# A change to a kernel

A Trainium2 kernel in raw Bass. Each change is traced through the code before it is run; then its result is given, and at the end why.

## The inputs

From the reference program:

~~~python
kernel_name = 'mk_cond_resid_d4_seqx_r8_9d1346'
~~~

The reference program's inputs, by name, type and shape:

~~~text
x: float32 [16, 128, 256]
cond_2048: float32 [16, 256]
L0_cond_W_emb: float32 [256, 512]
L0_cond_b_emb: float32 [512]
L0_cond_g_norm: float32 [256]
L0_cond_W_qkv: float32 [256, 768]
L0_cond_g_q: float32 [16]
L0_cond_g_k: float32 [16]
L0_cond_W_out: float32 [256, 256]
L1_cond_coupling: float32 [256, 256]
L1_cond_bias: float32 [256]
L2_cond_ada_w: float32 [256, 1536]
L2_cond_ada_b: float32 [1536]
L2_cond_qkv_w: float32 [256, 6144]
L2_cond_qkv_b: float32 [6144]
L2_cond_out_w: float32 [2048, 256]
L2_cond_out_b: float32 [256]
L2_cond_ffn_w1: float32 [256, 1024]
L2_cond_ffn_b1: float32 [1024]
L2_cond_ffn_w2: float32 [1024, 256]
L2_cond_ffn_b2: float32 [256]
L3_cond_W_ih: float32 [256, 768]
L3_cond_W_hh: float32 [256, 768]
L3_cond_b_ih: float32 [768]
L3_cond_b_hh: float32 [768]
~~~

## The kernel

This version passes the check below. Parts that the changes do not touch are left out, as marked.

~~~python
from contextlib import ExitStack
import numpy as np
import concourse.bass as bass
from concourse import mybir
F32 = mybir.dt.float32
F32R = mybir.dt.float32r
F16 = mybir.dt.float16
ACT = mybir.ActivationFunctionType
ALU = mybir.AluOpType
AX_X = mybir.AxisListType.X
MUL, ADD, SUB = ALU.mult, ALU.add, ALU.subtract
P = 128
B, T, D = 16, 128, 256
C = D // P
TOK = B * T
NB = TOK // 512
BB = B // NB
H0, D0 = 16, 16
H2, D2 = 16, 128
FF = 4 * D
DT, EPSILON, ALPHA, BETA, CLAMP = 0.01, 0.08, 0.7, 0.8, 20.0
# ... lines 22 to 25 left out
HS = 64.0
EARLY = 3
AHEAD = 3
# ... lines 29 to 34 stand in the diff
    def __init__(self, eng, sem):
        self.eng, self.sem, self.n = eng, sem, 0
    def __call__(self, ins):
        ins.then_inc(self.sem, 1)
        self.n += 1
        return self.n
    def wait(self, n):
        self.eng.wait_ge(self.sem, n)
def prepare(nc, ctx, a, g):
    sb = lambda name, shape, dt=F32: ctx.enter_context(nc.sbuf_tensor(name, shape, dt))
    sem = lambda name: ctx.enter_context(nc.semaphore(name))
    cond = sb("cond", [B, D])
    rows = sb("rows", [V_ROWS, P])
    x_tok = sb("x_tok", [P, B, D])
    xn_tok = sb("xn_tok", [P, B, D])
    square = sb("square", [P, 2, D])
# ... lines 51 to 53 left out
    w_emb = sb("w_emb", [P, C, 2 * D])
    coup = sb("coup", [P, C, D])
# ... lines 56 to 60 left out
    coup_n = sb("coup_n", [P, C * D])
    gain = sb("gain", [P, C, B])
    d_x = [sem(f"d_x{n}") for n in range(NB)]
# ... lines 64 to 67 left out
    act_chain = sem("act_chain")
    dve_chain = sem("dve_chain")
    rstd_ready = sem("rstd_ready")
# ... lines 71 to 77 stand in the diff
    with nc.Block() as block:
        @block.sync
        def _(sp):
            sp.dma_start(cond[:, :], a["cond_2048"]).then_inc(d_cond, 16)
            for n in range(NB):
                bs = slice(BB * n, BB * n + BB)
                sp.dma_start(x_tok[:, bs, :], x_in[:, bs, :]).then_inc(d_x[n], 16)
            by_chunk = lambda w: w.rearrange("(c p) n -> p c n", p=P)
            sp.dma_start(w_emb[:, :, :], by_chunk(a["L0_cond_W_emb"])).then_inc(d_emb, 16)
# ... lines 87 to 93 stand in the diff
            G = nc.gpsimd
            made(G.memset(g.ident[:, :], 0.0))
            made(G.memset(g.mean_w[:, :], 1.0 / D))
            n = made(G.memset(g.block_w[:, :], 1.0 / D0))
            made.wait(n)
# ... lines 99 to 103 left out
            made.wait(n)
# ... lines 105 to 107 left out
            made.wait(n)
            G.memset(ones_row[:, :], 1.0).then_inc(consts_made, 1)
        @block.scalar
        def _(act):
# ... lines 112 to 114 left out
            for v, w in ((V_GNORM, "L0_cond_g_norm"), (V_BEMB, "L0_cond_b_emb"),
                         (V_BIAS1, "L1_cond_bias"), (V_ADAB, "L2_cond_ada_b"),
# ... lines 117 to 124 left out
            chain = Count(act, act_chain)
            for b in range(B):
                act.wait_ge(d_x[b // BB], 16)
                if b >= 2:
                    chain.wait(b - 1)
                n = chain(A.activation(square[:, b % 2, :], x_tok[:, b, :], ACT.Square,
                                       accum_out=sum_sq[:, b:b + 1]))
            chain.wait(n)
            act.wait_ge(dve_chain, 1)
            n = chain(A.activation(log_ms[:, :], sum_sq[:, :], ACT.Ln, bias=g.eps6[:, :], scale=1.0 / D))
            chain.wait(n)
            A.activation(rstd[:, :], log_ms[:, :], ACT.Exp, scale=-0.5).then_inc(rstd_ready, 1)
            for n in range(2 * NB):
# ... lines 138 to 143 stand in the diff
            chain = Count(dve, dve_chain)
            chain(V.memset(g.eps6[:, :], EPS))
            dve.wait_ge(small_full, 1)
            V.tensor_copy(g.condT[:, :, :], bank[0][:, 0:W1]).then_inc(small_out, 1)
            dve.wait_ge(small_full, 2)
            V.tensor_copy(g.vec[:, :], bank[1][:, 0:V_ROWS]).then_inc(small_out, 1)
# ... lines 150 to 155 left out
            n = chain(V.tensor_scalar(g.coup_scale[:, 3:4], bank[0][:, 0:1], 1e-30, None, ALU.max))
            chain.wait(n)
            for i, step in enumerate((DT / 2, DT, DT / 6)):
                chain(V.tensor_scalar(g.coup_scale[:, i:i + 1], g.coup_scale[:, 3:4], step, None, MUL))
            n = chain(V.reciprocal(coup_inv[:, :], g.coup_scale[:, 3:4]))
            chain.wait(n)
            n = chain(V.tensor_scalar(coup_n[:, :], bank[2][:, :], coup_inv[:, 0:1], None, MUL))
            chain.wait(n)
            n = chain(V.tensor_copy(g.coup_hi[:, :], coup_n[:, :]))
            chain.wait(n)
            chain(V.tensor_tensor(g.coup_lo[:, :], coup_n[:, :], g.coup_hi[:, :], SUB))
            dve.wait_ge(small_full, 6)
            for m in range(2 * C):
                src = bank[1][:, B * m:B * m + B]
                bias = g.vec[:, V_BEMB + m:V_BEMB + m + 1]
                if m < C:
                    n = chain(V.tensor_scalar(gain[:, m, :], src, bias, 1.0, ADD, ADD))
                else:
# ... lines 174 to 194 stand in the diff
            pe.wait_ge(pool_made, 4)
            pe.wait_ge(d_cond, 16)
            for c in range(C):
                last = M.transpose(bank[0][:, B * c:B * c + B], cond[:, P * c:P * c + P], g.ident[0:B, 0:B])
            last.then_inc(small_full, 1)
            pe.wait_ge(d_rows, 16 * 13)
            M.transpose(bank[1][:, 0:V_ROWS], rows[:, :], g.ident[0:V_ROWS, 0:V_ROWS]).then_inc(small_full, 1)
            pe.wait_ge(d_coup, 16)
            for cm in range(C):
                for cn in range(C):
                    o = D * cm + P * cn
                    last = M.transpose(bank[2][:, o:o + P], coup[:, cn, P * cm:P * cm + P], g.ident[:, :])
            last.then_inc(small_full, 1)
            pe.wait_ge(small_out, 3)
            M.transpose(bank[3][0:1, 0:P], coup_abs[:, :], g.ident[:, :]).then_inc(small_full, 1)
            pe.wait_ge(small_out, 4)
            pe.wait_ge(consts_made, 1)
            M.matmul(bank[0][:, 0:1], ones_row[:, :], coup_top[:, :], start=True, stop=True).then_inc(small_full, 1)
            pe.wait_ge(d_emb, 16)
            for m in range(2 * C):
                for c in range(C):
                    last = M.matmul(bank[1][:, B * m:B * m + B], w_emb[:, c, P * m:P * m + P],
                                    g.condT[:, c, :], start=(c == 0), stop=(c == C - 1))
            last.then_inc(small_full, 1)
            def tiles(src, n, out, full):
                c = n // NB
                for i in range(BB):
                    last = M.transpose(out[:, P * i:P * i + P], src[:, BB * (n % NB) + i, P * c:P * c + P],
                                       g.ident[:, :])
                last.then_inc(full, 1)
            for n in range(2 * NB):
                pe.wait_ge(d_x[n % NB], 16)
                if n >= 2:
                    pe.wait_ge(x_out, n - 1)
                tiles(x_tok, n, bank[4 + n % 2], x_full)
# ... lines 230 to 236 stand in the diff
    sem = lambda name: ctx.enter_context(nc.semaphore(name))
    square = sb("square0", [P, 2, 512])
    rstd = [g.x1[:, :, :, :].rearrange("p t c b -> p (t c b)"), g.x2_flat[:, 0:C * TOK]]
# ... lines 240 to 247 left out
    units = [(w, m, n) for w in range(2) for m in range(C) for n in range(NB)]
    bank = g.bank
    def place(t, u):
        w, m, n = units[u]
        return t[:, m, 512 * n:512 * n + 512]
    xm = lambda c, n: g.xm[:, c, BB * n:BB * n + BB, :].rearrange("p b t -> p (b t)")
    with nc.Block() as block:
# ... lines 255 to 258 left out
        def _(pe):
            M = nc.tensor
            pe.wait_ge(g.d_w0, 32)
            def mean_square(u):
                pe.wait_ge(sq_ready, u + 1)
                if u >= 2:
                    pe.wait_ge(log_ready, u - 1)
                M.matmul(bank[4 + u % 2][:, :], g.block_w[:, :], square[:, u % 2, :], start=True,
                         stop=True).then_inc(ms_full, 1)
            for u, (w, m, n) in enumerate(units):
                if u >= 4:
                    pe.wait_ge(raw_out, u - 3)
                for c in range(C):
                    o = D * w + P * m
# ... lines 273 to 281 stand in the diff
                for k in range(2):
                    for c in range(C):
                        last = M.matmul(bank[6 + i % 2][:, D * k:D * k + D], g.xm[:, c, 2 * i + k, :],
                                        g.w_qkv0[:, c, 2 * D:3 * D], start=(c == 0), stop=(c == C - 1))
                last.then_inc(v_full, 1)
        @block.scalar
        def _(act):
            A = nc.scalar
            def logarithm(u):
                act.wait_ge(ms_full, u + 1)
                A.activation(rstd[u // 8][:, 512 * (u % 8):512 * (u % 8) + 512], bank[4 + u % 2][:, :], ACT.Ln,
                             bias=g.eps6[:, :]).then_inc(log_ready, 1)
            for w in range(2):
# ... lines 295 to 303 left out
                for i in range(2):
                    part = rstd[w][:, 2048 * i:2048 * i + 2048]
                    A.activation(part, part, ACT.Exp, scale=-0.5).then_inc(rstd_ready, 1)
# ... lines 307 to 315 left out
        def _(dve):
            V = nc.vector
            chain = Count(dve, dve_chain)
            heads = g.block_w[:, :].rearrange("p (h e) -> p h e", e=D0)
            n = chain(V.tensor_reduce(even[:, :], heads[:, ::2, 0], op=ADD, axis=AX_X))
            chain.wait(n)
            n = chain(V.tensor_scalar(even[:, :], even[:, :], float(D0), None, MUL))
            chain.wait(n)
            n = chain(V.tensor_scalar(odd[:, :], even[:, :], -1.0, 1.0, MUL, ADD))
            chain.wait(n)
            chain(V.tensor_scalar(gains[:, 0:1], g.vec[:, V_GQ:V_GQ + 1], D0 ** -0.5, None, MUL))
            chain(V.tensor_tensor(gains[:, 1:2], g.vec[:, V_GK:V_GK + 1], even[:, :], MUL))
            n = chain(V.tensor_tensor(gains[:, 2:3], g.vec[:, V_GK:V_GK + 1], odd[:, :], MUL))
            chain.wait(n)
            def normalise(dst, src, gain, u):
                dve.wait_ge(rstd_ready, u // 4 + 1)
                return V.scalar_tensor_tensor(place(dst, u), place(src, u), gains[:, gain:gain + 1],
# ... lines 333 to 345 left out
def attend0(nc, ctx, a, g):
    sb = lambda name, shape, dt=F32: ctx.enter_context(nc.sbuf_tensor(name, shape, dt))
    sem = lambda name: ctx.enter_context(nc.semaphore(name))
# ... lines 349 to 353 left out
    o0 = g.xm
    w_res = sb("w_res0", [P, C, D])
    s_full, max_ready, p_ready = sem("s_full"), sem("max_ready"), sem("p_ready")
# ... lines 357 to 363 stand in the diff
    with nc.Block() as block:
# ... lines 365 to 376 stand in the diff
                for i in range(4):
                    for u in (2 * w, 2 * w + 1):
                        b, r = divmod(u, 4)
                        rs = slice(32 * r, 32 * r + 32)
                        last = M.matmul(bank[u % 4][:, T * i:T * i + T], g.q0[rs, i // 2, T * b:T * b + T],
                                        g.k0[i % 2][rs, i // 2, T * b:T * b + T], start=True, stop=True)
                last.then_inc(s_full, 1)
            def turn(u):
# ... lines 385 to 387 left out
                for i in range(4):
                    last = M.transpose(bank[4 + u % 2][:, T * i:T * i + T], prob[:, u % 6, i, :], g.ident[:, :])
                last.then_inc(t_full, 1)
# ... lines 391 to 398 stand in the diff
                    m, e = divmod(i, 2)
                    for u in (2 * w, 2 * w + 1):
                        r = u % 4
                        last = M.matmul(bank[6 + b % 2][32 * r:32 * r + 32, T * m:T * m + T],
# ... lines 403 to 405 left out
            for w in range(U // 2 + 3):
                if w < U // 2:
                    scores(w)
                if 2 <= w < U // 2 + 2:
# ... lines 410 to 415 left out
            for i in range(C * NB):
                m, n = divmod(i, NB)
                if i >= 3:
                    pe.wait_ge(y_out, i - 2)
                for c in range(C):
                    last = M.matmul(bank[i % 3][:, :], w_res[:, c, P * m:P * m + P],
                                    o0[:, c, BB * n:BB * n + BB, :].rearrange("p b t -> p (b t)"),
# ... lines 423 to 425 left out
        def _(dve):
            V = nc.vector
            for c in range(C):
                ws = w_res[:, c, :]
                V.tensor_copy(ws, g.w_out0[:, c, :]).then_inc(w_copied, 1)
# ... lines 431 to 442 stand in the diff
                V.tensor_reduce(neg_max[:, u % 4, :], bank[u % 4][:, :].rearrange("p (h k) -> p h k", h=4),
                                op=ALU.max, axis=AX_X, negate=True).then_inc(max_ready, 1)
# ... lines 445 to 449 left out
            def inverse(u):
                dve.wait_ge(p_ready, u + 1)
                if u >= 4:
                    dve.wait_ge(pn_ready, u - 3)
                V.reciprocal(inv[:, u % 4, :], sums[:, u % 4, :]).then_inc(inv_ready, 1)
            for w in range(U // 2 + 2):
                if w < U // 2:
# ... lines 457 to 470 stand in the diff
                dve.wait_ge(y_full, i + 1)
                V.tensor_tensor(g.x1[:, :, m, bs].rearrange("p t b -> p b t"),
                                bank[i % 3][:, :].rearrange("p (b t) -> p b t", b=BB),
                                g.xT[:, m, bs, :], ADD).then_inc(y_out, 1)
        @block.scalar
        def _(act):
# ... lines 477 to 481 left out
            for u in range(U):
# ... lines 483 to 487 left out
                for i in range(4):
                    last = A.activation(prob[:, u % 6, i, :], bank[u % 4][:, T * i:T * i + T], ACT.Exp,
                                        bias=neg_max[:, u % 4, i:i + 1], accum_out=sums[:, u % 4, i:i + 1])
# ... lines 491 to 496 left out
            for m in range(C):
                act.wait_ge(y_out, NB * (m + 1))
                A.activation(g.drive[:, 0:T, m, :], g.x1[:, :, m, :], ACT.Identity,
                             bias=g.drive_b[:, m:m + 1], scale=DT / 2)
        @block.gpsimd
        def _(pool):
            G = nc.gpsimd
            G.tensor_scalar(g.drive_b[:, :], g.vec[:, V_BIAS1:V_BIAS1 + C], DT / 2,
                            -ALPHA / BETA * DT / 2, MUL, ADD).then_inc(bias_made, 1)
            for u in range(U):
                pool.wait_ge(inv_ready, u + 1)
                G.tensor_tensor(prob[:, u % 6, :, :], prob[:, u % 6, :, :],
# ... lines 509 to 514 stand in the diff
        for k in range(4):
            pe[r + 2 + 2 * k] = ("mean", n, k)
            pe[r + 20 + k] = ("var", n, k)
# ... lines 518 to 535 left out
    for n in range(EARLY):
        for at, item in [(15, ("square", n, 0)), (18, ("square", n, 1)), (25, ("log", n)), (26, ("rstd", n))] + [
                (28 + 2 * k + half, ("modulate", n, k, half)) for k in range(4) for half in range(2)] + [
                (37, ("high", n, 0)), (40, ("high", n, 1))]:
            i = ready(n) + at
# ... lines 541 to 549 left out
def store_tile(sp, g, n, i, src):
    if i % 12 < 8:
        src = src.rearrange("p (g x) -> p g x", g=NB)
    return sp.dma_start(tile_place(g, n, i), src)
def tile_products(nc, g, out, n, i, lo, hi, full):
    hg, k = divmod(i, 12)
    for m in range(lo, hi):
# ... lines 557 to 563 left out
        ins = nc.tensor.matmul(out, stat[w == 2], mov[w == 1], start=(m == 0), stop=(m == 5))
    if hi == 6:
        ins.then_inc(full, 1)
def tile_bias(g, i):
# ... lines 568 to 571 left out
    return g.vec[:, V_QKB + H2 + h:V_QKB + H2 + h + 1]
def scan1(nc, ctx, a, g):
    sb = lambda name, shape, dt=F32: ctx.enter_context(nc.sbuf_tensor(name, shape, dt))
    sem = lambda name: ctx.enter_context(nc.semaphore(name))
# ... lines 576 to 611 left out
        sem(n + "_1") for n in ("mod_ready", "modp_ready", "xh_ready", "xl_ready", "tile_full", "tile_out"))
    d_tile = [sem(f"d_tile{i}") for i in range(RING)]
    xc = sb("xc_1", [P, C, 512])
# ... lines 615 to 620 stand in the diff
    quarter = lambda k: slice(128 * k, 128 * k + 128)
    times = lambda n: slice(TB * n, TB * n + TB)
    f32 = lambda v: float(np.float32(v))
    Q_IN_S2, Q_IN_S3, Q_IN_S4 = f32(1.0 + h), f32(1.0 - h * e), f32(0.5 + h * k * e)
    S2_IN_Y, S3_IN_Y, S4_IN_Y = f32((1.0 + 2 * h * k * e) / 3), f32((2.0 - 2 * h * e) / 3), f32(2.0 / 3)
    want = (2.0 - 2 * h * k * k * e + 2 * h * k * e - 2 * h * e + 1.0) / 3
    Q_IN_Y = (want - S2_IN_Y * (1.0 + Q_IN_S2 - (1.0 + h)) - S3_IN_Y * (1.0 + Q_IN_S3 - (1.0 - h * e))
              - S4_IN_Y * (0.5 + Q_IN_S4 - (0.5 + h * k * e)))
# ... lines 629 to 634 stand in the diff
                if m >= C:
                    sp.wait_ge(wl_ready, 16 * (m - C + 1))
                sp.dma_start(w_raw[:, c, :], w[:, c, H2 * D2 * part:H2 * D2 * (part + 1)]).then_inc(d_w[c], 16)
            for u in range(g.tiles_out):
                sp.wait_ge(tile_out, u + 1)
                store_tile(sp, g, u // TILES, u % TILES, stage[:, u % RING, :]).then_inc(d_tile[u % RING], 16)
# ... lines 641 to 643 left out
        def _(dve):
            V = nc.vector
            STT = V.scalar_tensor_tensor
            cond = g.condT[:, :, :].rearrange("p c b -> p (c b)")
# ... lines 648 to 679 left out
            def piece(i):
                if W_AT + 4 <= i < W_AT + 100:
                    w_low(i - W_AT - 4)
                kind, *of = dve_at.get(i, (None,))
                if kind == "sum":
                    sums(*of)
                elif kind == "centre":
                    centre(*of)
                elif kind == "scaled":
                    scaled(*of)
                elif kind == "low":
                    x_low(*of)
            V.tensor_scalar(g.q_bias[:, :], g.vec[:, V_QKB:V_QKB + H2], D2 ** -0.5, None, MUL).then_inc(qb_made, 1)
            for j in range(T):
# ... lines 694 to 696 left out
                def do(ins):
                    ins.then_inc(dve_done, 1)
# ... lines 699 to 702 left out
                def low(stage):
                    dve.wait_ge(th_ready, 4 * j + stage)
                    V.tensor_tensor(th_lo[:, :], th_f, th_hi[:, :], SUB).then_inc(lo_ready, 1)
                def advance(stage, out, scale, n):
                    piece(4 * j + stage - 1)
                    dve.wait_ge(coupled_ready, 4 * j + stage)
                    after(n)
                    STT(out, coupled, g.coup_scale[:, scale:scale + 1], rest, MUL, ADD).then_inc(s_ready, 1)
                def stage_input(stage):
                    dve.wait_ge(s_ready, 4 * j + stage)
# ... lines 713 to 779 left out
        def _(pool):
            G = nc.gpsimd
            for j in range(T):
                if j:
                    pool.wait_ge(dve_done, ND * j - 1)
                else:
                    pool.wait_ge(init, 2)
# ... lines 787 to 792 stand in the diff
                        last = G.tensor_scalar(xc[:, 1, TB * b:TB * b + TB], xc[:, 1, TB * b:TB * b + TB],
                                               g.ada[:, C + 1, b:b + 1], g.ada[:, 1, b:b + 1], MUL, ADD)
                    last.then_inc(modp_ready, 1)
        @block.scalar
        def _(act):
# ... lines 798 to 806 left out
            def logarithm(n):
                act.wait_ge(var_full, 4 * n + 4)
                A.activation(rstd[:, :], VAR[:, :], ACT.Ln, bias=g.eps6[:, :]).then_inc(log_ready, 1)
            def root(n):
                act.wait_ge(log_ready, n + 1)
                A.activation(rstd[:, :], rstd[:, :], ACT.Exp, scale=-0.5).then_inc(rstd_ready, 1)
            def modulate(n, k, half):
                act.wait_ge(xhat_ready, 8 * n + C * k + 1)
                for b in (4 * k + 2 * half, 4 * k + 2 * half + 1):
                    last = A.activation(xc[:, 0, TB * b:TB * b + TB], xc[:, 0, TB * b:TB * b + TB], ACT.Identity,
                                        bias=g.ada[:, 0, b:b + 1], scale=g.ada[:, C, b:b + 1])
                last.then_inc(mod_ready, 1)
            def x_high(n, c):
                if c == 0:
                    act.wait_ge(mod_ready, 8 * n + 8)
                    if n:
                        act.wait_ge(tile_full, TILES * n)
# ... lines 824 to 829 stand in the diff
                if u >= RING:
                    act.wait_ge(d_tile[u % RING], 16 * (u // RING))
                out, src = stage[:, u % RING, :], TILE_BANK[u % 5][:, :]
                if i % 12 < 8:
                    A.activation(out, src, ACT.Identity, bias=tile_bias(g, i),
                                 scale=D2 ** -0.5 if i % 12 < 4 else 1.0).then_inc(tile_out, 1)
                else:
                    A.activation(out, src, ACT.Copy).then_inc(tile_out, 1)
            def piece(i):
                if W_AT <= i < W_AT + 96 and i % 4 == 0:
                    w_high((i - W_AT) // 4)
                kind, *of = act_at.get(i, (None,))
                if kind == "square":
                    squared(*of)
                elif kind == "log":
                    logarithm(*of)
                elif kind == "rstd":
                    root(*of)
                elif kind == "modulate":
                    modulate(*of)
                elif kind == "high":
# ... lines 851 to 856 stand in the diff
                for i, s in enumerate((y, s2, s3, s4_half)):
                    act.wait_ge(s_ready, 4 * j + i + 1)
                    scale = 2.0 if i == 3 else 1.0
                    A.activation(th_hi[:, :], s, ACT.Tanh, scale=scale).then_inc(hi_ready, 1)
                    A.activation(th_f, s, ACT.Tanh, scale=scale).then_inc(th_ready, 1)
                    piece(4 * j + i)
        @block.tensor
        def _(pe):
            def product(w, th, first, last):
                for c in range(C):
                    for m in range(C):
                        o = D * c + P * m
                        ins = nc.tensor.matmul(coupled[:, B * m:B * m + B], w[:, o:o + P],
                                               th[:, B * c:B * c + B], start=(first and c == 0 and m == 0),
                                               stop=(last and c == C - 1), skip_group_check=True)
                return ins
            def average(out, src, k, full):
                for c in range(C):
                    ins = nc.tensor.matmul(out[:, quarter(k)], g.mean_w[:, :], src(c), start=(c == 0), stop=(c == C - 1))
                ins.then_inc(full, 1)
# ... lines 877 to 885 left out
            def piece(i):
                kind, *of = pe_at.get(i, (None,))
                if kind == "mean":
                    n, k = of
                    pe.wait_ge(x2_ready, 8 * n + C * k + C)
                    average(MEAN, lambda c: g.x2[:, c, 4 * k:4 * k + 4, times(n)], k, mean_full)
                elif kind == "var":
                    n, k = of
                    pe.wait_ge(sq_ready, C * n + C)
# ... lines 895 to 900 stand in the diff
                product(g.coup_lo, th_hi, False, False)
                pe.wait_ge(lo_ready, i + 1)
                product(g.coup_hi, th_lo, False, True).then_inc(coupled_ready, 1)
                piece(i)
def load_unit(sp, g, u, what):
# ... lines 906 to 910 left out
    elif what == "k":
# ... lines 912 to 916 left out
def load_values(sp, g, u, n):
    hg, bg = divmod(u, 4)
    s = u % AHEAD
    values = g.v_dram[n, bg].rearrange("(b t) c -> t b c", b=BB)
    sp.dma_start(g.v2[s][TB * n:TB * n + TB, :, :], values[:, :, 512 * hg:512 * hg + 512]).then_inc(g.d_v[s], 16)
def finish_kv(nc, ctx, a, g):
    sb = lambda name, shape, dt=F32: ctx.enter_context(nc.sbuf_tensor(name, shape, dt))
    sem = lambda name: ctx.enter_context(nc.semaphore(name))
# ... lines 925 to 928 left out
    stage = sb("tile_stage_3", [P, RING, 512])
# ... lines 930 to 937 left out
    bank = g.bank
# ... lines 939 to 943 left out
    def modulate(eng, c, sem_done):
        for h in range(2):
            eng.wait_ge(xhat_ready, C * h + c + 1)
            for b in range(8 * h, 8 * h + 8):
                last = eng.tensor_scalar(xc[:, c, TB * b:TB * b + TB], xc[:, c, TB * b:TB * b + TB],
                                         g.ada[:, C + c, b:b + 1], g.ada[:, c, b:b + 1], MUL, ADD)
            last.then_inc(sem_done, 1)
            yield h
    def evacuate(eng, v, copy):
# ... lines 953 to 955 left out
        copy(stage[:, v % RING, :], bank[3 + v % 5][:, :], todo[v][1]).then_inc(tile_out[v % 2], 1)
    with nc.Block() as block:
        @block.sync
        def _(sp):
# ... lines 960 to 963 left out
            for v, (m, i) in enumerate(todo):
                sp.wait_ge(tile_out[v % 2], v // 2 + 1)
                store_tile(sp, g, m, i, stage[:, v % RING, :]).then_inc(d_tile[v % RING], 16)
# ... lines 967 to 978 left out
        def _(pe):
            M = nc.tensor
# ... lines 981 to 984 left out
            for h in range(2):
                pe.wait_ge(x2_ready, C * h + C)
                for c in range(C):
                    last = M.matmul(bank[1 + h][:, 0:HALF], g.mean_w[:, :], g.x2[:, c, bs(h), late],
# ... lines 989 to 992 left out
            for h in range(2):
                pe.wait_ge(sq_ready, C * h + C)
                for c in range(C):
                    last = M.matmul(bank[1 + h][:, 0:HALF], g.mean_w[:, :], square[:, c, cols(h)],
# ... lines 997 to 1001 left out
            for c in range(C):
                for h in range(H2):
                    last = M.matmul(bank[0][:, c:c + 1], g.ow_raw[:, h, P * c:P * c + P], g.vec[:, V_VB + h:V_VB + h + 1],
# ... lines 1005 to 1010 left out
        def _(dve):
# ... lines 1012 to 1049 left out
            V.tensor_tensor(g.out_b2[:, :], bank[0][:, 0:C], g.vec[:, V_OUTB:V_OUTB + C], ADD).then_inc(bias_made, 1)
# ... lines 1051 to 1055 left out
        def _(act):
            A = nc.scalar
            def copy(out, src, i):
                if i % 12 < 8:
                    return A.activation(out, src, ACT.Identity, bias=tile_bias(g, i),
                                        scale=D2 ** -0.5 if i % 12 < 4 else 1.0)
# ... lines 1062 to 1068 left out
            for h in range(2):
                act.wait_ge(var_full, h + 1)
                A.activation(rstd[:, cols(h)], bank[1 + h][:, 0:HALF], ACT.Ln, bias=g.eps6[:, :]).then_inc(log_ready, 1)
            for h in range(2):
                act.wait_ge(log_ready, h + 1)
                A.activation(rstd[:, cols(h)], rstd[:, cols(h)], ACT.Exp, scale=-0.5).then_inc(rstd_ready, 1)
# ... lines 1075 to 1083 left out
def norm_split(nc, ctx, a, g, tag, scale, shift, xh, xl, loads):
    sb = lambda name, shape, dt=F32: ctx.enter_context(nc.sbuf_tensor(name + tag, shape, dt))
    sem = lambda name: ctx.enter_context(nc.semaphore(name + tag))
    xc = sb("centred", [P, C, NB, 512])
# ... lines 1088 to 1095 left out
    bank = g.bank
# ... lines 1097 to 1110 left out
    with nc.Block() as block:
# ... lines 1112 to 1115 left out
        def _(pe):
            M = nc.tensor
# ... lines 1118 to 1155 left out
        def _(act):
# ... lines 1157 to 1167 left out
            for n in range(0, NB, 2):
                squares(n)
                squares(n + 1)
                for i in range(2):
                    act.wait_ge(var_full, n + i + 1)
                    A.activation(log_var[:, i, :], bank[4 + n + i][:, :], ACT.Ln, bias=g.eps6[:, :]).then_inc(log_ready, 1)
                for i in range(2):
# ... lines 1175 to 1177 left out
                    A.activation(rstd[:, i, :], log_var[:, i, :], ACT.Exp, scale=-0.5).then_inc(rstd_ready, 1)
# ... lines 1179 to 1183 left out
def attend2(nc, ctx, a, g):
    sb = lambda name, shape, dt=F32: ctx.enter_context(nc.sbuf_tensor(name, shape, dt))
    sem = lambda name: ctx.enter_context(nc.semaphore(name))
    HG, UNITS, GROUPS, PR = 4, 16, 64, 4
# ... lines 1188 to 1211 left out
    bank = g.bank
# ... lines 1213 to 1215 left out
    with nc.Block() as block:
# ... lines 1217 to 1229 left out
        def _(pe):
            M = nc.tensor
# ... lines 1232 to 1282 left out
        def _(act):
# ... lines 1284 to 1300 left out
            for i in range(SLOTS + 1):
                if in_range(i):
# ... lines 1303 to 1306 left out
                    for h in range(HG):
                        last = A.activation(prob[:, i % PR, h, :], SB[i % 2][:, T * h:T * h + T], ACT.Exp,
                                            bias=neg_max[:, i % PR, h:h + 1], accum_out=sums[:, i % PR, h:h + 1])
# ... lines 1310 to 1389 left out
def ffn_gru(nc, ctx, a, g, xh, xl, out):
    sb = lambda name, shape, dt=F32: ctx.enter_context(nc.sbuf_tensor(name, shape, dt))
    sem = lambda name: ctx.enter_context(nc.semaphore(name))
# ... lines 1393 to 1427 left out
    bank = g.bank
# ... lines 1429 to 1437 left out
    at = {s: [] for s in range(T)}
# ... lines 1439 to 1470 left out
    def emptied(eng, i):
        kind, n, m = uses[i]
# ... lines 1473 to 1484 left out
    with nc.Block() as block:
        @block.tensor
        def _(pe):
            M = nc.tensor
            def part(outs, parts, lo, hi):
                for i in range(lo, hi):
# ... lines 1491 to 1493 left out
                    ins = M.matmul(bank_, s, m, start=(first and w == 0), stop=(last and w == 2))
                    if outs[k] is not None and w == 2:
                        ins.then_inc(outs[k], 1)
# ... lines 1497 to 1552 left out
            def product(out_, gate, w, state, last):
                for c in range(C):
                    for k in range(C):
                        o = D * gate + P * k
                        ins = M.matmul(out_[:, B * k:B * k + B], w[:, c, o:o + P], state[:, B * c:B * c + B],
# ... lines 1558 to 1605 left out
        def _(act):
            A = nc.scalar
            def gelu(n, m):
# ... lines 1609 to 1612 left out
                A.activation(act_f[:, u % 3, :], FB[i % 3][:, :], ACT.Gelu,
                             bias=g.vec[:, V_B1 + m:V_B1 + m + 1]).then_inc(gelu_ready, 1)
# ... lines 1615 to 1625 left out
            def gates_out(n, m):
                i = banked["gi", n, m]
                act.wait_ge(fill_full, i + 1)
                if m < 2 * C:
                    dst, bias = gi_hi[:, n % 2, :, m, :], b_rz[:, m:m + 1]
                else:
                    dst, bias = gi_n[:, n % 2, :, m - 2 * C, :], g.vec[:, V_BIH + m:V_BIH + m + 1]
                A.activation(dst, FB[i % 3][:, :].rearrange("p (b t) -> p t b", b=B), ACT.Identity, bias=bias).then_inc(gi_out, 1)
            def turned(lap, q, i):
# ... lines 1635 to 1637 left out
                A.activation(o_sb[:, q, :], FB[i % 3][:, 0:D], ACT.Copy).then_inc(o_out, 1)
            A.activation(warm[:, :], g.eps6[:, :], ACT.Gelu)
            act.wait_ge(g.d_ff, 32)
            for stage, hi, lo in pieces:
                A.activation(hi, stage, ACT.Copy).then_inc(wh_ready, 1)
            for m in range(M1):
# ... lines 1644 to 1648 left out
                if m in (4, 5):
                    A.activation(w_hh[:, m - 4, :], g.w_h[:, m - 4, :], ACT.Copy, scale=HS).then_inc(wh_hi, 1)
# ... lines 1651 to 1654 left out
            for s in range(T):
# ... lines 1656 to 1659 left out
                A.activation(tr[:, :], RB[:, 0:W], ACT.Tanh, scale=0.5 / HS).then_inc(r_ready, 1)
# ... lines 1661 to 1663 left out
                A.activation(tz[:, :], ZB[:, 0:W], ACT.Tanh, scale=0.5 / HS).then_inc(z_ready, 1)
                act.wait_ge(pre_ready, s + 1)
                A.activation(cand[:, :], pre[:, :], ACT.Tanh).then_inc(cand_ready, 1)
                for kind, n, m, _, hi in at[s - 1] if s else ():
# ... lines 1668 to 1672 left out
                    elif kind == "out":
# ... lines 1674 to 1677 left out
            for q in (0, 2):
                act.wait_ge(fill_full, len(uses) + q + 1)
                act.wait_ge(d_out[q], 64 * (LAPS - 1))
                A.activation(o_sb[:, q, :], FB[(len(uses) + q) % 3][:, 0:D], ACT.Copy).then_inc(o_out, 1)
# ... lines 1682 to 1684 left out
        def _(dve):
            V = nc.vector
            STT = V.scalar_tensor_tensor
            cond = g.condT[:, :, :].rearrange("p c b -> p (c b)")
# ... lines 1689 to 1693 left out
            def gated(n, m):
# ... lines 1695 to 1698 left out
                STT(y_gated[:, m, :].rearrange("p (b t) -> p b t", b=B), YB[m][:, :].rearrange("p (b t) -> p b t", b=B),
                    g.vec[:, V_B2 + m:V_B2 + m + 1], g.ada[:, 5 * C + m, :].unsqueeze(2).broadcast_to([P, B, TB]),
# ... lines 1701 to 1715 left out
            for i, (stage, hi, lo) in enumerate(pieces):
                dve.wait_ge(wh_ready, i + 1)
                V.tensor_tensor(lo, stage, hi.bitcast(F32), SUB).then_inc(wl_ready, 1)
# ... lines 1719 to 1785 left out
            V.tensor_copy(o_sb[:, 1, :], FB[(len(uses) + 1) % 3][:, 0:D]).then_inc(o_last, 1)
            dve.wait_ge(fill_full, len(uses) + 4)
            dve.wait_ge(d_out[3], 64 * (LAPS - 1))
            V.tensor_copy(o_sb[:, 3, :], YB[0][:, 0:D]).then_inc(o_last, 1)
        @block.gpsimd
        def _(pool):
# ... lines 1792 to 1794 left out
            G.tensor_tensor(b_rz[:, :], g.vec[:, V_BIH:V_BIH + G3], g.vec[:, V_BHH:V_BHH + G3], ADD).then_inc(bhn_made, 1)
            for c in range(C):
                G.tensor_copy(b_hf[:, B * c:B * c + B],
                              g.vec[:, V_BHH + 2 * C + c:V_BHH + 2 * C + c + 1].broadcast_to([P, B])).then_inc(init, 1)
# ... lines 1799 to 1829 left out
def layers(nc, a, out):
    g = Shared()
    with ExitStack() as whole:
        def sb(ctx, name, shape, dt=F32):
            return ctx.enter_context(nc.sbuf_tensor(name, shape, dt))
        sem = lambda name: whole.enter_context(nc.semaphore(name))
        g.bank = [whole.enter_context(nc.psum_tensor(f"bank{i}", [P, 512], F32)) for i in range(8)]
# ... lines 1837 to 1840 left out
        g.condT = sb(whole, "condT", [P, C, B])
        g.vec = sb(whole, "vec", [P, V_ROWS])
        g.coup_scale = sb(whole, "coup_scale", [P, 4])
        g.coup_hi = sb(whole, "coup_hi", [P, C * D], F16)
        g.coup_lo = sb(whole, "coup_lo", [P, C * D], F16)
        g.gain0 = sb(whole, "gain0", [P, C, B])
        g.shift0 = sb(whole, "shift0", [P, C, B])
        g.ada = sb(whole, "ada", [P, 6 * C, B])
# ... lines 1849 to 1851 left out
        g.d_w0, g.d_ada = sem("d_w0"), sem("d_ada")
# ... lines 1853 to 1855 left out
        g.x2_dram = nc.dram_tensor("x2_in", [P, C, B, T], F32, kind="Internal").ap()
        with ExitStack() as scan:
            g.x1 = sb(scan, "x1", [P, T, C, B])
            g.drive = sb(scan, "drive", [P, T + 1, C, B])
# ... lines 1860 to 1866 stand in the diff
                    prepare(nc, ctx, a, g)
                g.q0 = sb(layer0, "q0", [P, C, TOK])
                g.k0 = [sb(layer0, f"k0_{i}", [P, C, TOK]) for i in range(2)]
                g.v0 = sb(layer0, "v0", [P, 2, B, D])
# ... lines 1871 to 1874 left out
            g.q_dram, g.k_dram = (nc.dram_tensor(n, [4, NB, P, 4, 4, 128], F32, kind="Internal").ap()
                                  for n in ("queries", "keys"))
            g.v_dram = nc.dram_tensor("values", [4, NB, P, H2 * D2], F32, kind="Internal").ap()
# ... lines 1878 to 1880 left out
            first = g.x1[:, :, :, :].rearrange("p t c b -> p (t c b)").rearrange(
                "p (s h n b t) -> p s h n b t", s=2, h=4, n=4, b=BB)
            g.q_raw, g.k2 = [first[:, 0]], [first[:, 1]]
            g.v2 = [sb(scan, "v2_0", [P, BB, 512])[:, :, :]]
# ... lines 1885 to 1897 left out
        with ExitStack() as last:
            g.keep_area = sb(last, "keep_area", [P, 3 * TB * 2 * C * B])
            g.stage_area = sb(last, "stage_area", [P, 2 * C * FF + 2 * C * 3 * D])
            g.x2_in = g.keep_area[:, 0:C * TOK].rearrange("p (c b t) -> p c b t", c=C, b=B)
            o, areas = 0, []
            for k, n in ((C, FF), (FF // P, D), (C, 3 * D), (C, 3 * D)):
# ... lines 1904 to 1915 left out
_INS = ["x", "cond_2048", "L0_cond_W_emb", "L0_cond_b_emb", "L0_cond_g_norm", "L0_cond_W_qkv", "L0_cond_g_q",
        "L0_cond_g_k", "L0_cond_W_out", "L1_cond_coupling", "L1_cond_bias", "L2_cond_ada_w", "L2_cond_ada_b",
        "L2_cond_qkv_w", "L2_cond_qkv_b", "L2_cond_out_w", "L2_cond_out_b", "L2_cond_ffn_w1", "L2_cond_ffn_b1",
        "L2_cond_ffn_w2", "L2_cond_ffn_b2", "L3_cond_W_ih", "L3_cond_W_hh", "L3_cond_b_ih", "L3_cond_b_hh"]
def kernel(**inputs):
# ... lines 1921 to 1926 left out
    for name in _INS:
        a = _np.ascontiguousarray(inputs[name])
        arrays[f"in_{name}_dram"] = a
        aps[name] = nc.dram_tensor(f"in_{name}_dram", a.shape, _mybir.dt.from_np(a.dtype), kind="ExternalInput").ap()
    out = nc.dram_tensor("out_0_dram", (B, T, D), F32, kind="ExternalOutput").ap()
# ... lines 1932 to 1934 left out
~~~

## The check

Each version is built for the chip and then run in the instruction-level simulator with its race detector on. The run must end, and the outputs must be finite and agree with the reference within bounds. A version can fail by a data race, a semaphore race, a deadlock, NaN or inf, wrong values, a read of memory that it has not written, or a refusal by the build. The simulator fills memory that was never written with NaN and refuses most reads of bytes that still belong to an earlier tile.

## Change 1, to the kernel above

~~~diff
--- before.py
+++ after.py
@@ -29,6 +29,7 @@
 RING = 6
 TILES = 3 * H2
 W_AT = 20
+ADA_AT = 6
 V_GNORM, V_BEMB, V_BIAS1, V_ADAB, V_QKB, V_OUTB, V_B1, V_B2, V_GQ, V_GK, V_BIH, V_BHH, V_VB, V_ROWS = (
     0, 2, 6, 8, 20, 52, 54, 62, 64, 65, 66, 72, 78, 94)
 class Count:
@@ -71,7 +72,8 @@
     xn_ready = sem("xn_ready")
     small_full = sem("small_full")
     small_out = sem("small_out")
-    xn_full, xn_out = sem("xn_full"), sem("xn_out")
+    xn_full, xn_out = sem("xn_full"), [sem(f"xn_out{i}") for i in range(2)]
+    gains_made = sem("gains_made")
     x_full, x_out = sem("x_full"), sem("x_out")
     x_in = a["x"].rearrange("b t f -> t b f")
     bank = g.bank
@@ -87,7 +89,6 @@
             sp.dma_start(coup[:, :, :], by_chunk(a["L1_cond_coupling"])).then_inc(d_coup, 16)
             sp.dma_start(g.w_qkv0[:, :, :], by_chunk(a["L0_cond_W_qkv"])).then_inc(g.d_w0, 16)
             sp.dma_start(g.w_out0[:, :, :], by_chunk(a["L0_cond_W_out"])).then_inc(g.d_w0, 16)
-            sp.dma_start(g.ada_w[:, :, :], by_chunk(a["L2_cond_ada_w"])).then_inc(g.d_ada, 16)
         @block.gpsimd
         def _(pool):
             made = Count(pool, pool_made)
@@ -138,6 +139,15 @@
                 act.wait_ge(x_full, n + 1)
                 A.activation(g.xT[:, n // NB, BB * (n % NB):BB * (n % NB) + BB, :],
                              bank[4 + n % 2][:, :], ACT.Copy).then_inc(x_out, 1)
+            act.wait_ge(gains_made, 1)
+            for n in range(1, 2 * NB, 2):
+                act.wait_ge(xn_full, n + 1)
+                c = n // NB
+                for i in range(BB):
+                    b = BB * (n % NB) + i
+                    last = A.activation(g.xm[:, c, b, :], bank[6 + n % 2][:, P * i:P * i + P], ACT.Identity,
+                                        scale=g.gain0[:, c, b:b + 1], bias=g.shift0[:, c, b:b + 1])
+                last.then_inc(xn_out[1], 1)
         @block.vector
         def _(dve):
             V = nc.vector
@@ -174,21 +184,21 @@
                     chain(V.tensor_scalar(g.shift0[:, m - C, :], src, bias, None, ADD))
             chain.wait(n)
             for c in range(C):
-                n = chain(V.tensor_scalar(g.gain0[:, c, :], gain[:, c, :],
-                                          g.vec[:, V_GNORM + c:V_GNORM + c + 1], None, MUL))
+                last = V.tensor_scalar(g.gain0[:, c, :], gain[:, c, :], g.vec[:, V_GNORM + c:V_GNORM + c + 1], None, MUL)
+            last.then_inc(gains_made, 1)
             dve.wait_ge(rstd_ready, 1)
             for b in range(B):
                 V.tensor_scalar(xn_tok[:, b, :], x_tok[:, b, :], rstd[:, b:b + 1], None,
                                 MUL).then_inc(xn_ready, 1)
-            chain.wait(n)
-            for n in range(2 * NB):
+            dve.wait_ge(gains_made, 1)
+            for n in range(0, 2 * NB, 2):
                 dve.wait_ge(xn_full, n + 1)
                 c = n // NB
                 for i in range(BB):
                     b = BB * (n % NB) + i
                     last = V.tensor_scalar(g.xm[:, c, b, :], bank[6 + n % 2][:, P * i:P * i + P],
                                            g.gain0[:, c, b:b + 1], g.shift0[:, c, b:b + 1], MUL, ADD)
-                last.then_inc(xn_out, 1)
+                last.then_inc(xn_out[0], 1)
         @block.tensor
         def _(pe):
             M = nc.tensor
@@ -230,7 +240,7 @@
             for n in range(2 * NB):
                 pe.wait_ge(xn_ready, BB * (n % NB) + BB)
                 if n >= 2:
-                    pe.wait_ge(xn_out, n - 1)
+                    pe.wait_ge(xn_out[n % 2], n // 2)
                 tiles(xn_tok, n, bank[6 + n % 2], xn_full)
 def project0(nc, ctx, a, g):
     sb = lambda name, shape, dt=F32: ctx.enter_context(nc.sbuf_tensor(name, shape, dt))
@@ -273,9 +283,12 @@
                     last = M.matmul(bank[u % 4][:, :], g.w_qkv0[:, c, o:o + P], xm(c, n),
                                     start=(c == 0), stop=(c == C - 1))
                 last.then_inc(raw_full, 1)
-                if u:
+                if 1 <= u <= 8:
                     mean_square(u - 1)
-            mean_square(len(units) - 1)
+                elif u >= 12:
+                    mean_square(u - 4)
+            for u in range(12, len(units)):
+                mean_square(u)
             for i in range(B // 2):
                 if i >= 2:
                     pe.wait_ge(v_out, i - 1)
@@ -357,7 +370,6 @@
     inv_ready, pn_ready = sem("inv_ready"), sem("pn_ready")
     t_full, t_out, o_full, o_out = sem("t_full"), sem("t_out"), sem("o_full"), sem("o_out")
     w_made, y_full, y_out = sem("w_made"), sem("y_full"), sem("y_out")
-    ada_full, ada_out = sem("ada_full"), sem("ada_out")
     bias_made, w_copied = sem("bias_made"), sem("w_copied")
     bank = g.bank
     U = B * 4
@@ -365,12 +377,6 @@
         @block.tensor
         def _(pe):
             M = nc.tensor
-            pe.wait_ge(g.d_ada, 16)
-            for m in range(6 * C):
-                for c in range(C):
-                    last = M.matmul(bank[7][:, B * m:B * m + B], g.ada_w[:, c, P * m:P * m + P],
-                                    g.condT[:, c, :], start=(c == 0), stop=(c == C - 1))
-            last.then_inc(ada_full, 1)
             def scores(w):
                 if w >= 2:
                     pe.wait_ge(p_ready, 2 * w - 2)
@@ -391,8 +397,6 @@
             def weigh(w):
                 b = w // 2
                 pe.wait_ge(t_out, 2 * w + 2)
-                if b == 1:
-                    pe.wait_ge(ada_out, 1)
                 if w % 2 == 0 and b >= 2:
                     pe.wait_ge(o_out, b - 1)
                 for i in range(4):
@@ -431,12 +435,8 @@
                 dve.wait_ge(w_copied, c + 1)
                 sl = slice(P * c, P * c + P)
                 V.tensor_tensor(w_res[:, c, sl], g.w_out0[:, c, sl], g.ident[:, :], ADD).then_inc(w_made, 1)
-            dve.wait_ge(ada_full, 1)
-            for m in range(6 * C):
-                one = 1.0 if m // C in (1, 4) else 0.0
-                last = V.tensor_scalar(g.ada[:, m, :], bank[7][:, B * m:B * m + B],
-                                       g.vec[:, V_ADAB + m:V_ADAB + m + 1], one, ADD, ADD)
-            last.then_inc(ada_out, 1)
+            for m in (2, 8):
+                V.tensor_scalar(g.vec[:, V_ADAB + m:V_ADAB + m + 2], g.vec[:, V_ADAB + m:V_ADAB + m + 2], 1.0, None, ADD)
             def top(u):
                 if u >= 4:
                     dve.wait_ge(p_ready, u - 3)
@@ -457,14 +457,14 @@
                     dve.wait_ge(s_full, w + 1)
                     top(2 * w)
                     top(2 * w + 1)
+                if 1 <= w <= U // 2:
+                    inverse(2 * w - 2)
                 if w >= 2:
                     turned(2 * w - 4)
-                if w < U // 2:
-                    inverse(2 * w)
+                if 1 <= w <= U // 2:
+                    inverse(2 * w - 1)
                 if w >= 2:
                     turned(2 * w - 3)
-                if w < U // 2:
-                    inverse(2 * w + 1)
             for i in range(C * NB):
                 m, n = divmod(i, NB)
                 bs = slice(BB * n, BB * n + BB)
@@ -509,6 +509,9 @@
                                 inv[:, u % 4, :].unsqueeze(2).broadcast_to([P, 4, T]), MUL).then_inc(pn_ready, 1)
 def plan():
     pe, act, dve = {}, {}, {}
+    for m in range(6 * C):
+        pe[ADA_AT + m] = ("ada", m)
+        act[ADA_AT + m + 1] = ("ada", m)
     ready = lambda n: 4 * TB * (n + 1)
     for n in range(EARLY):
         r = ready(n)
@@ -615,6 +618,8 @@
     square = sb("square_1", [P, C, 512])
     rstd = sb("rstd_1", [P, 512])
     stage = sb("tile_stage", [P, RING, 512])
+    ada_w = stage[:, :, :].rearrange("p u x -> p (u x)").rearrange("p (c n) -> p c n", c=C)
+    ada_full, ada_out = sem("ada_full"), sem("ada_out")
     w_raw = g.x2_flat[:, 0:C * H2 * D2].rearrange("p (c n) -> p c n", c=C)
     pe_at, act_at, dve_at, g.tiles_out = plan()
     MEAN, VAR, TILE_BANK = g.bank[1], g.bank[2], g.bank[3:8]
@@ -629,6 +634,7 @@
     with nc.Block() as block:
         @block.sync
         def _(sp):
+            sp.dma_start(ada_w, a["L2_cond_ada_w"].rearrange("(c p) n -> p c n", p=P)).then_inc(g.d_ada, 16)
             w = a["L2_cond_qkv_w"].rearrange("(c p) n -> p c n", p=P)
             for m in range(6):
                 part, c = divmod(m, C)
@@ -787,6 +793,8 @@
                 G.tensor_scalar(p_scaled, p, P_IN_P, None, MUL).then_inc(pool_done, 1)
                 G.tensor_scalar(g3, drive[:, W1 * j:W1 * j + W1], 1.0 / 3, None, MUL).then_inc(pool_done, 1)
                 n, at = divmod(j - TB - 7, TB)
+                if n == 0 and at == 0:
+                    pool.wait_ge(ada_out, 6 * C)
                 for k in ((0,), (1, 2), (3,))[at] if n >= 0 and at < 3 else ():
                     pool.wait_ge(xhat_ready, 8 * n + C * k + 2)
                     for b in range(4 * k, 4 * k + 4):
@@ -824,6 +832,10 @@
                 else:
                     act.wait_ge(modp_ready, 4 * n + 4)
                 A.activation(g.x_hi[:, c, :], xc[:, c, :], ACT.Copy).then_inc(xh_ready, 1)
+            def modulation(m):
+                act.wait_ge(ada_full, m + 1)
+                A.activation(g.ada[:, m, :], g.bank[7][:, B * m:B * m + B], ACT.Identity,
+                             bias=g.vec[:, V_ADAB + m:V_ADAB + m + 1]).then_inc(ada_out, 1)
             def evacuate(n, i):
                 u = TILES * n + i
                 act.wait_ge(tile_full, u + 1)
@@ -851,6 +863,8 @@
                     x_high(*of)
                 elif kind == "out":
                     evacuate(*of)
+                elif kind == "ada":
+                    modulation(*of)
             act.wait_ge(qb_made, 1)
             A.activation(warm[:, :], g.eps6[:, :], ACT.Tanh)
             for j in range(T):
@@ -895,6 +909,14 @@
                     average(VAR, lambda c: square[:, c, quarter(k)], k, var_full)
                 elif kind == "tile":
                     half_tile(*of)
+                elif kind == "ada":
+                    m, = of
+                    if m == 0:
+                        pe.wait_ge(g.d_ada, 16)
+                    for c in range(C):
+                        ins = nc.tensor.matmul(g.bank[7][:, B * m:B * m + B], ada_w[:, c, P * m:P * m + P],
+                                               g.condT[:, c, :], start=(c == 0), stop=(c == C - 1))
+                    ins.then_inc(ada_full, 1)
             for i in range(4 * T):
                 pe.wait_ge(hi_ready, i + 1)
                 product(g.coup_hi, th_hi, True, False)
@@ -1860,7 +1882,6 @@
             with ExitStack() as layer0:
                 g.w_out0 = sb(layer0, "w_out0", [P, C, D])
                 g.w_qkv0 = sb(layer0, "w_qkv0", [P, C, 3 * D])
-                g.ada_w = sb(layer0, "ada_w", [P, C, 6 * D])
                 g.xT = sb(layer0, "xT", [P, C, B, T])
                 g.xm = sb(layer0, "xm", [P, C, B, T])
                 with ExitStack() as ctx:
~~~

### Trace

1. Hunks in order.
   - `ADA_AT = 6` is a new schedule constant.
   - prepare: `xn_out` becomes two semaphores and `gains_made` is new. The `ada_w` load leaves. ACT takes odd xn tiles (bank 7) and DVE even ones (bank 6).
   - project0: `mean_square` calls are reordered (banks 4 and 5).
   - attend0: the ada product (bank 7) and its waits leave. Two in-place adds on `g.vec` arrive. `inverse` runs one trip later.
   - plan and scan1: ada products run on PE at pieces 6 to 17 and on ACT at 7 to 18. `ada_w` is a view of `stage`. Pool gains a wait on `ada_out`.
   - layers: `g.ada_w` leaves, so space falls.

2. prepare, gains. ACT reads `g.gain0` and `g.shift0` after `act.wait_ge(gains_made, 1)`. The shift0 writes are chain counted, and `chain.wait(n)` precedes the gain0 multiplies. `last` is the c=1 multiply, and c=0 is ahead of it on the strict FIFO DVE. DVE also waits `gains_made` itself. Every read has its writer behind that one increment.

3. prepare, tile ring. PE at n=2 waits `xn_out[0] >= 1`, from DVE's n=0. At n=3 it waits `xn_out[1] >= 1`, from ACT's n=1. At n=7 it waits `xn_out[1] >= 3`, from n=1, 3, 5. Each semaphore has one incrementing engine. ACT reaches this loop after its x copies, and PE finishes the x tiles before the xn tiles, so no cycle forms. DVE and ACT hold different banks, and each writes its own (c, b) rows of `g.xm`. ACT's scale and bias are [P,1] SBUF pointers and its output goes to SBUF, which is legal.

4. project0. There are 16 units. Trips u=1..8 call 0..7, u=12..15 call 8..11, and the tail calls 12..15: each once, in order. Can the later calls block?
   - At u=12 PE waits `raw_out >= 9`, which needs unit 8 evacuated, then issues mean square 8.
   - With two square slots, square 10 needs mean square 8, issued at u=12. At u=13 the wait is 10, needing unit 9 only. At u=14 it is 11, needing unit 10.
   - `log_ready` for call 8 is 7 and for call 9 is 8, both from w=0 units whose products were issued by u=8.
   
   The ACT order in lines 295 to 303 is left out. With the visible waits, no cycle appears.

5. attend0, vec. Old code added 1.0 where `m // C in (1, 4)`, so m = 2, 3, 8, 9. New code adds it to columns V_ADAB+2..3 and +8..9: the same set. Pool's concurrent read is columns 6 and 7, while the adds touch 10, 11, 16, 17. The next printed reader is ACT in scan1, a later Block. Bank 7 is first written by `weigh` for b=1, and nothing earlier in this block uses it now, so the removed wait has no remaining purpose.

6. attend0, reordered DVE loop, U=64.
   - w=0: tops 0, 1. w=1: tops 2, 3, inverse 0, 1. w=2: tops 4, 5, inverse 2, turned 0, inverse 3, turned 1.
   - PE at w=2 turns 0 and 1, needing `pn_ready` from inverse 0 and 1, done at DVE w=1. DVE w=1 needs `s_full >= 2`, and scores(1) precede that turn.
   - Middle, w=10: inverse(18) waits `p_ready >= 19`. Exp 18 needs its max (DVE w=9), and its prob slot was last used by unit 12, turned by PE at trip 8. Its sums slot needs inverse 14, done at w=8.
   - End: w=32 does inverse 62 and 63, w=33 does turned 62 and 63.
   
   All 64 are covered, and no need points to a later trip.

7. scan1, `ada_w`. `stage` holds 6*512 = 3072 floats per partition, and the view needs 2*1536 = 3072. SP loads it and PE waits `g.d_ada >= 16` at m=0. ACT first writes `stage` in `evacuate`, after it has waited `ada_full` up to 12 and `tile_full`, both behind PE's last ada read. No overwrite can come early, and no unwritten word is read.

8. scan1, keys. Pieces 6 to 18 lie below W_AT=20, and the first mean is at ready(0)+2 with ready(0)=4*TB=128 (16 batches times TB=32 make 512 columns). No dictionary entry is replaced. Bank 7 is also `TILE_BANK[4]`, used only after the first four tiles. ACT waits `ada_full` m+1 at piece m+7, and PE issued m at piece m+6, so no wait points forward.

9. Bank 7 between PE and ACT. At piece i, ACT reads columns of m=i-7 while PE at its piece i writes m+1 in the same bank and all quadrants. Does something order them?
   - PE's piece i follows `pe.wait_ge(lo_ready, i + 1)`, which follows ACT's `th_ready`. ACT issues modulation after that tanh. So the tanh is ordered before the PE write, but modulation itself is not.
   - PE's piece i+1 waits `hi_ready` from a tanh queued behind the modulation, so only the same-index pair is open.
   - The bytes are disjoint, 16 columns each. The Trainium skill's PSUM page warns that an engine pair on one bank and quadrant at the same moment collides, even with disjoint columns.
   - Timing: modulation is 16 columns, immediately behind the tanh, roughly 300 to 400 ns with two pointer-like operands at most (scale is immediate here). PE must await the semaphore to DVE, a subtraction of 32 columns, a semaphore to PE and then four coupling matmuls. The two come close, with PE usually later.
   
   This is open by semaphores and separated only by the dependency latency. It stays as the main risk.

10. Does a start flag harm earlier columns? `start=(c == 0)` clears bits of the whole bank, but each earlier m is closed after c=1 and its data stay. The values survive.

11. Readers of `g.ada`. Pool waits `ada_out >= 12` at j=TB+7=39, before its first use. ACT's own `modulate` comes at piece 28 past ready(0), far behind modulation. Between them lies the loop `hi_ready`, coupling, `s_ready`, which ACT waits on. All twelve columns m exist, each with bias, and m = 2, 3, 8, 9 with the extra 1.0, so shift and scale values match the old ones.

12. Weighing. Rings, counts, aliasing and values all close. The one weak access is ACT's read of bank 7 beside PE's write of the next columns: disjoint bytes, ordered only through the `lo_ready` path in time. A bank check based purely on ordering would report a race there first. One based on overlapping bytes, or on accesses meeting in time, would likely not. The byte hazard is closed by `act.wait_ge(ada_full, m + 1)`. The forecast is a pass, with a data race in bank 7 as the alternative.

Verdict before the run: it passes the check (chance of passing: 66 in 100).

### Result

The version failed with a data race.

~~~text
PsumBankConflict: PSUM bank conflict (core 0): PE WRITE(bank7) and the earlier Activation READ(bank7) both use PSUM bank 7, partitions 0-31, and nothing orders them: the earlier instruction is Activation instruction #399 and engine PE is only synchronized with Activation instructions through #398.
Prior Instruction I-13099 : ACT Activation wait:S[ada_full]>=1 out=[dt.float32@ada_set:[[192, 128], [1, 16]]] in=[dt.float32@bank7_set:[[512, 128], [1, 16]], dt.float32@vec_set+8:[[94, 128], [1, 1]], 1, 0] func=ActivationFunctionType.Identity  update:S[ada_out]++1
Current Instruction I-15308 :  PE Matmult out=[dt.float32@bank7_set+16:[[512, 128], [1, 16]]] in=[dt.float32@condT_set:[[32, 128], [1, 16]], dt.float32@tile_stage_set+128:[[3072, 128], [1, 128]]] start_tensor_calc=True stop_tensor_calc=False tile_size=(128, 128) tile_position=(0, 0) 
~~~

## Trying a fix

Step 9 found it: I-13099 is the modulation reading bank 7, I-15308 the next ada product at column 16, and PE is synchronised only through #398, the tanh before #399. PE must wait on `ada_out` for m before product m, which keeps one bank and the schedule.

~~~diff
--- before.py
+++ after.py
@@ -914,4 +914,6 @@
                     if m == 0:
                         pe.wait_ge(g.d_ada, 16)
+                    else:
+                        pe.wait_ge(ada_out, m)
                     for c in range(C):
                         ins = nc.tensor.matmul(g.bank[7][:, B * m:B * m + B], ada_w[:, c, P * m:P * m + P],
~~~

Product m now follows modulation m-1, the last reader of bank 7. No cycle forms: that modulation is in ACT's piece of the same index and needs `ada_full >= m`, given one piece earlier on PE. Increment m+1 of `ada_out` follows PE's wait through `ada_full`, and Pool's wait for 12 is unchanged. Memory use stays the same. The remaining risk is a fault later in the run, such as the reused `stage` bytes, where reading finds none. Chance of passing: 90 in 100.

The patched version passed the check.

The run confirms that ordering product m behind modulation m-1 clears the report and passes; the patched version was not run on a chip. The patch cures the fault, giving up the overlap of those two. "PE must wait" is too strong: banks 6 and 7 used alternately would also separate adjacent products, and `hi_ready` already orders modulation m-2 before product m. No run tested the other hunks alone.

## Why change 1 failed

The deciding rule comes from the PSUM skill page and the message: a TensorE write and a ScalarE read of one bank and quadrant that nothing orders conflict even at disjoint columns.

Before the change, attend0 issued all the ada products ahead of one `ada_full` increment and read them only after it. `pe.wait_ge(ada_out, 1)` then held PE's next use of that bank until the reads were done.

A chip could be harmed: the page reports error 1004 and wrong data when such accesses meet. Whether they meet here depends on timing (not run).

The trace in hindsight. Step 9 found the exact pair: "modulation itself is not" ordered, in "the same bank and all quadrants", and it cited the collision rule. Step 12 kept it as the alternative but forecast a pass, assuming without support that a check would compare bytes or moments, and that latency separated the two. Latency is not an order, and `act.wait_ge(ada_full, m + 1)` orders only the product before its own modulation. The check runs with a race detector on and lists a data race as a failure, so a pair that step 9 had found unordered in one bank should have weighed for a failure.

Step 2 suggests more than the code gives on one point. The shift0 call does not assign `n`, so `chain.wait(n)` reaches only the last `gain` write. What stands behind `gains_made` for shift0 is DVE queue order; the patched version keeps those lines.

To carry over. When a change interleaves PE products with ACT evacuations in one PSUM bank, find the semaphore that orders each evacuation before the next PE write to that bank and quadrant; disjoint columns and latency do not replace it. The same holds for any two of TensorE, ScalarE and VectorE on one bank and quadrant, two reads included.
